# A change to a kernel

A Trainium2 kernel in raw Bass. Each change is traced through the code before it is run; then its result is given, and at the end why.

## The inputs

The reference program's inputs, by name, type and shape:

~~~text
x: float32 [1250, 768]
src: int32 [41250]
dst: int32 [41250]
L0_gnn_Wsrc: float32 [2, 768, 768]
L0_gnn_bsrc: float32 [2, 768]
L0_gnn_Wdst: float32 [2, 768, 768]
L0_gnn_bdst: float32 [2, 768]
L0_gnn_attn: float32 [2, 8, 96]
L0_gnn_ln_w: float32 [2, 768]
L0_gnn_ln_b: float32 [2, 768]
L0_gnn_on_w: float32 [768]
L0_gnn_on_b: float32 [768]
L0_mix_W_qkv: float32 [768, 2304]
L0_mix_b_qkv: float32 [2304]
L0_mix_W_out: float32 [768, 768]
L0_mix_b_out: float32 [768]
L0_ffn_in_weight: float32 [384, 768]
L0_ffn_in_bias: float32 [384]
L0_ffn_out_weight: float32 [384, 768]
~~~

## The kernel

This version passes the check below. Parts that the changes do not touch are left out, as marked.

~~~python
from contextlib import ExitStack, contextmanager
import concourse.bass as bass
from concourse import mybir
F32, BF16, I32 = mybir.dt.float32, mybir.dt.bfloat16, mybir.dt.int32
ALU, ACT, AX = mybir.AluOpType, mybir.ActivationFunctionType, mybir.AxisListType
P = 128
N, D, E = 1250, 768, 41250
LAYERS, H = 2, 8
HD = D // H
NT = -(-N // P)
FULL = N // P
LAST = N - FULL * P
KC = D // P
HALF = D // 2
HK = P // H
HW = HD + 1
# ... lines 17 to 19 left out
HM = 4
HH = H // HM
G = 4
ME = G * P
TILE_BITS = 7
UNROLL = 4
S = 32
QS = P // S
QS_BITS = 2
NS = NT * QS
TILES = (E + NS * (P - 1)) // P
NM = -(-TILES // G)
COLS = -(-NM * G // P)
# ... lines 33 to 42 left out
MIX_D = 64
# ... lines 44 to 46 left out
EP, ER = 125, E // 125
# ... lines 48 to 50 left out
    def __init__(self, engine, sem, at=0):
        self.engine, self.sem, self.at = engine, sem, at
    def __call__(self, instruction):
        self.at = self.at + 1
# ... lines 55 to 57 left out
    def sb(name, shape, dtype=F32):
        return ctx.enter_context(nc.sbuf_tensor(name, shape, dtype))
# ... lines 60 to 75 left out
class Norm:
    SIGNALS = ["stats_done", "order", "applied"]
    def __init__(self, sb, name, sems, count=NT):
# ... lines 79 to 97 left out
    def scales(self, step):
# ... lines 99 to 103 left out
        step(dve.tensor_tensor(self.dev[:], means, self.mean[:].unsqueeze(2).broadcast_to([P, n, 4]), ALU.subtract))
# ... lines 105 to 115 left out
    def apply(self, dve, data, gain, offset):
        if gain is None:
            with dve.Fori(0, NT) as t:
                dve.tensor_scalar(rows_of(data, t), rows_of(data, t), self.mean[:, bass.ds(t, 1)], self.rstd[:, bass.ds(t, 1)],
                                  ALU.subtract, ALU.mult).then_inc(self.applied, 1)
            dve.wait_ge(self.applied, NT)
        else:
            with dve.Fori(0, NT) as t:
                dve.scalar_tensor_tensor(rows_of(data, t), rows_of(data, t), self.mean[:, bass.ds(t, 1)], gain[:],
                                         ALU.subtract, ALU.mult).then_inc(self.applied, 1)
# ... lines 126 to 130 left out
def load_and_norm(x, nc, nodes, ident, iota_p, node_of, iota_row, row_valid, head_mask, head_rows, quarter_mask, **_):
    with ExitStack() as ctx:
# ... lines 133 to 136 left out
        with nc.Block() as block:
# ... lines 138 to 143 left out
            def _(pool):
                pool.memset(ident[:], 0.0).then_inc(made, 1)
                pool.memset(row_valid[:], 1.0).then_inc(made, 1)
                pool.wait_ge(made, 2)
                pool.affine_select(out=ident[:], in_=ident[:], compare_op=ALU.not_equal, fill=1.0, base=0,
# ... lines 149 to 161 left out
            def _(dve):
                dve.memset(nodes[:, FULL, :], 0.0).then_inc(pad_zero, 1)
                dve.wait_ge(made, 4)
                dve.tensor_reduce(head_mask[:], by_head(ident[:]), AX.XY, ALU.add).then_inc(pad_zero, 1)
                quarters = ident[:].rearrange("p (j a m) -> p j a m", j=QS, m=HM)[:, :, 0:HH, :]
# ... lines 167 to 170 left out
                dve.tensor_copy(head_rows[:].rearrange("p (m d) -> p m d", m=HM), head_of[:].unsqueeze(2).broadcast_to([P, HM, S])).then_inc(pad_zero, 1)
# ... lines 172 to 174 left out
def pad_and_check(src, dst, nc, src_pad, dst_pad, unsorted, **_):
    with ExitStack() as ctx:
        sb = allocator(nc, ctx)
        zeros = sb("pc_zeros", [1, ME], I32)
        here_i, next_i = sb("pc_here_i", [EP, ER], I32), sb("pc_next_i", [EP, ER], I32)
        here, after, falls = sb("pc_here", [EP, ER]), sb("pc_after", [EP, ER]), sb("pc_falls", [EP, ER])
# ... lines 181 to 184 left out
        with nc.Block() as block:
# ... lines 186 to 205 left out
            def _(dve):
# ... lines 207 to 210 left out
                step(dve.tensor_copy(after[:], next_i[:]))
                step(dve.tensor_tensor(falls[:], here[:], after[:], ALU.is_gt))
# ... lines 213 to 321 left out
        at = j * NM
# ... lines 323 to 327 left out
def index_edges(dst, nc, ident, iota_p, node_of, iota_row, src_index, dst_local, first_dst, still_first, block_of, sum_of,
                src_pad, dst_pad, local_rows, global_rows, run_flags, block_list, **_):
    with ExitStack() as ctx:
        sb = allocator(nc, ctx)
        before = sb("ix_before", [1, 1])
        dst_i, dst_f, junk = sb("ix_dst_i", [EP, ER], I32), sb("ix_dst_f", [EP, ER]), sb("ix_junk", [EP, ER])
        count, ones = sb("ix_count", [EP, NS]), sb("ix_ones", [EP, P])
        start = sb("ix_start", [P, NS + 1])
        first = sb("ix_first", [P, NS + 1])
        size, size_i, none = sb("ix_size", [P, NS]), sb("ix_size_i", [P, NS], I32), sb("ix_none", [P, NS])
        tile_no, step_to = sb("ix_tile_no", [P, COLS]), sb("ix_step", [P, NS - 1])
        passed, part = sb("ix_passed", [P, COLS, NS - 1]), sb("ix_part", [P, COLS, NS - 1])
        quarter = sb("ix_quarter", [P, COLS], I32)
        blk, blk_i, shift = sb("ix_blk", [P, COLS]), sb("ix_blk_i", [P, COLS], I32), sb("ix_shift", [P, COLS])
# ... lines 342 to 349 left out
        spare = sb("ix_spare", [1, G])
# ... lines 351 to 357 left out
        with nc.Block() as block:
            @block.sync
            def _(sp):
# ... lines 361 to 370 left out
                sp.dma_start(block_of[:].rearrange("o (m j) -> o m j", j=G), block_list[0:G * NM].rearrange("(o j m) -> o m j", o=1, j=G),
# ... lines 372 to 387 left out
            def _(pe):
                pe.wait_ge(counted, 1)
                pe.matmul(ps[:, 0, 0:NS], ones[:], count[:], start=True, stop=True).then_inc(summed, 1)
                pe.wait_ge(cols_ready, 2)
                for c in range(COLS):
                    for k, what in enumerate((rows[:, c, 0, :], local[:, c, :])):
                        pe.transpose(ps[:, 1 + k, c * P:(c + 1) * P], what, ident[:]).then_inc(summed, 1)
# ... lines 395 to 400 left out
            def _(dve):
# ... lines 402 to 406 left out
                dve.memset(first[:, 0:1], 0.0).then_inc(order, 1)
# ... lines 408 to 411 left out
                for b in range(NS):
# ... lines 413 to 416 left out
                step(dve.tensor_copy(start[:, 1:], ps[:, 0, 0:NS]))
                step(dve.tensor_tensor(size[:], start[:, 1:], start[:, 0:NS], ALU.subtract))
# ... lines 419 to 422 left out
                step(dve.tensor_tensor_scan(first[:, 1:], none[:], size[:], 0.0, ALU.add, ALU.add))
                step(dve.tensor_tensor(passed[:], over(first[:, 1:NS], COLS), tile_no[:].unsqueeze(2).broadcast_to([P, COLS, NS - 1]), ALU.is_le))
# ... lines 425 to 431 left out
                step(dve.tensor_tensor(step_to[:], first[:, 1:NS], first[:, 0:NS - 1], ALU.subtract))
                step(dve.tensor_scalar(step_to[:], step_to[:], float(-P), None, ALU.mult))
                step(dve.tensor_tensor(step_to[:], step_to[:], start[:, 1:NS], ALU.add))
                step(dve.tensor_tensor(step_to[:], step_to[:], start[:, 0:NS - 1], ALU.subtract))
                step(dve.tensor_tensor(part[:], passed[:], over(step_to[:], COLS), ALU.mult))
                step(dve.tensor_reduce(base[:], part[:], AX.X, ALU.add))
                step(dve.tensor_scalar(shift[:], tile_no[:], float(P), None, ALU.mult))
                step(dve.tensor_tensor(base[:], base[:], shift[:], ALU.add))
# ... lines 440 to 442 left out
                step(dve.tensor_tensor(step_to[:], start[:, 2:], start[:, 1:NS], ALU.subtract))
# ... lines 444 to 446 left out
                step(dve.tensor_tensor(valid[:], end[:], base[:], ALU.subtract))
                step(dve.tensor_scalar(shift[:], blk[:], float(-S), 1.0, ALU.mult, ALU.add))
# ... lines 449 to 455 left out
                step(dve.tensor_tensor(local[:], rows[:, :, 1, :], shift[:].unsqueeze(2).broadcast_to([P, COLS, P]), ALU.add))
# ... lines 457 to 469 left out
                step(dve.tensor_copy(row[:].rearrange("p m j -> p (m j)"), block_of[:]))
# ... lines 471 to 474 left out
                step(dve.tensor_scalar(spare[:], iota_row[0:1, 0:G], float(NS - 1), None, ALU.add))
                step(dve.tensor_tensor(diff[:], spare[:].unsqueeze(1).broadcast_to([1, NM, G]), row[:], ALU.subtract))
# ... lines 477 to 479 left out
                step(dve.tensor_copy(sum_of[:], row[:].rearrange("p m j -> p (m j)")))
# ... lines 481 to 489 left out
def persistent(nc, sb):
    def dram(name, shape, dtype=F32):
        return nc.dram_tensor(name, shape, dtype).ap()
    return dict(
        nc=nc,
        ident=sb("ident", [P, P]),
# ... lines 496 to 500 left out
        head_rows=sb("head_rows", [P, P]),
        quarter_mask=sb("quarter_mask", [P, 2, G * HH]),
        row_valid=sb("row_valid", [P, NT]),
        src_index=sb("src_index", [P, NM + UNROLL, G], I32),
        dst_local=sb("dst_local", [P, NM, G], BF16),
        block_of=sb("block_of", [1, NM * G], I32),
        sum_of=sb("sum_of", [1, NM * G], I32),
# ... lines 508 to 523 left out
def project(layer, Wsrc, bsrc, Wdst, bdst, attn, dst_rows, sems, nc, ident, nodes, table, **_):
    with ExitStack() as ctx:
        sb = allocator(nc, ctx)
        weights = [sb(f"pr_w{s}", [P, KC, D]) for s in range(2)]
# ... lines 528 to 535 left out
        turned = ctx.enter_context(nc.psum_tensor("pr_turned", [P, 2 * BANK], F32))
# ... lines 537 to 547 left out
        with nc.Block() as block:
            @block.sync
            def _(sp):
# ... lines 551 to 553 left out
                for s, (w, loaded) in enumerate(((Wsrc, src_w_loaded), (Wdst, dst_w_loaded))):
                    sp.dma_start(weights[s][:], w.rearrange("l k n -> (l k) n")[bass.ds(layer * D, D), :]
# ... lines 556 to 598 left out
            def _(pe):
                def turn(t, b):
                    pe.wait_ge(node_ready, t + 1)
                    pe.wait_ge(node_t_ready, t + 1)
                    for c in range(KC):
                        last = pe.transpose(turned[:, c * P:(c + 1) * P], node[b][:, c * P:(c + 1) * P], ident[:])
# ... lines 605 to 613 left out
                def tile(t, b, more=True):
                    pe.wait_ge(node_t_ready, t + 2)
                    product(t, b, weights[0], src_w_loaded, src_ps, src_taken, src_done)
                    if more:
                        turn(t + 1, 1 - b)
                    product(t, b, weights[1], dst_w_loaded, dst_ps, dst_taken, dst_done)
# ... lines 620 to 623 left out
                turn(0, 0)
# ... lines 625 to 628 left out
                tile(NT - 1, 1, more=False)
            @block.vector
            def _(dve):
# ... lines 632 to 640 left out
                with dve.Fori(0, NT // 2) as i:
                    for b in range(2):
# ... lines 643 to 645 left out
                        for row, ps, offset, taken, done in ((src_row[b], src_ps, bias[0], src_taken, src_done),
                                                             (dst_row, dst_ps, bias[1], dst_taken, dst_done)):
                            dve.wait_ge(done, t + 1)
                            for half in range(2):
                                heads = slice(half * H // 2, (half + 1) * H // 2)
                                step(dve.tensor_tensor(by_head(row[:, 0:D])[:, heads], ps[:, half, 0:HALF].rearrange("p (h g r) -> p h g r", h=H // 2, r=QUAD),
# ... lines 652 to 658 left out
                                dve.sem_inc(row_ready, 1)
                        for s in range(SPLIT - 1):
                            dve.wait_ge(split_done, 3 * t + s + 1)
                            step(dve.tensor_tensor(dst_row[:], dst_row[:], parts[b][:, s, :], ALU.subtract))
                            dve.sem_inc(split_ready, 1)
                        dve.wait_ge(split_done, 3 * t + 3)
BANKS = 4
SCANS = 4
ADDS = 2 * G
EXPS = 1 + G
TAIL = 3
LOOPS = (NM - TAIL) // UNROLL
assert LOOPS * UNROLL + TAIL == NM
def landed(layer, b, rounds):
    return 16 * G * (layer * len(range(b, NM, UNROLL)) + rounds)
def places_of(nc, engine, places, m, macros, count=NS):
    return nc.values_load_multi_w_load_instructions(places[0:1, bass.ds(m * G, macros * G)], engines=(engine,), min_val=0, max_val=count - 1,
                                                    skip_runtime_bounds_check_because="a count of the blocks before the last one, or a spare one")[1]
def macro(i, k):
    return i * UNROLL + k, k % UNROLL, i + k // UNROLL
def attend(layer, sums, table, attn, local_rows, global_rows, run_flags, src_index, dst_local, first_dst, still_first, block_of, sum_of,
           iota_row, node_of, ident, head_mask, head_rows, quarter_mask, dst_rows, sems, nc, **_):
    with ExitStack() as ctx:
        sb = allocator(nc, ctx)
        rows = [sb(f"at_rows{b}", [P, G, TX]) for b in range(UNROLL)]
        index = [sb(f"at_index{b}", [P, G], I32) for b in range(UNROLL)]
        place = [sb(f"at_place{b}", [SP_ROWS, ME], BF16) for b in range(UNROLL)]
        relu = [sb(f"at_relu{c}", [P, ME]) for c in range(KC)]
# ... lines 687 to 693 stand in the diff
        lined = sb("at_lined", [P, G, S])
        spread = sb("at_spread", [P, G, H, S])
# ... lines 696 to 702 stand in the diff
        total = [ctx.enter_context(nc.psum_tensor(f"at_total{b}", [P, BANK], F32)) for b in range(2)]
        (attn_loaded, attn_turned, attn_ready, cleared, index_ready, index_seen, place_ready, turned_done, bent, heads_done, scanned,
         raised, dropped, turned_back, weights_ready, lined_ready, spread_ready, totalled, added, firsts, ends_loaded, merge_ready, merged,
         merge_seen) = names = [nc.alloc_semaphore("at_" + s) for s in (
             "attn_loaded", "attn_turned", "attn_ready", "cleared", "index_ready", "index_seen", "place_ready", "turned_done", "bent",
             "heads_done", "scanned", "raised", "dropped", "turned_back", "weights_ready", "lined_ready", "spread_ready", "totalled", "added",
             "firsts", "ends_loaded", "merge_ready", "merged", "merge_seen")]
        gathered = [nc.alloc_semaphore(f"at_gathered{b}") for b in range(UNROLL)]
        local_loaded = [nc.alloc_semaphore(f"at_local_loaded{b}") for b in range(UNROLL)]
        flags_loaded = [nc.alloc_semaphore(f"at_flags_loaded{b}") for b in range(UNROLL)]
        sems += [*names, *local_loaded, *flags_loaded]
        def chunk(b, c):
            return (b * KC + c) % BANKS
        def head_row(j):
            return heads[j * S:j * S + H, 0:P]
        def part(j):
            return total[j // 2][:, j % 2 * HH * HX:(j % 2 + 1) * HH * HX].rearrange("p (k d) -> p k d", k=HH)
        with nc.Block() as block:
            @block.sync
            def _(sp):
                for c in range(KC):
                    sp.dma_start(attn_rows[c:c + 1, :], attn.rearrange("l h d -> (l h d)")[bass.ds(layer * D, D)]
                                 .rearrange("(h c g r) -> c g h r", c=KC, g=HK // QUAD, r=QUAD)[c:c + 1]).then_inc(attn_loaded, 16)
                def load_local(m, b):
                    sp.dma_start(place[b][:], local_rows[bass.ds(m, 1)].rearrange("o j e -> o (j e)").broadcast_to([SP_ROWS, ME])).then_inc(local_loaded[b], 16)
                def load_flags(m, b):
                    sp.dma_start(flags[b][:].rearrange("p k e -> p (k e)"),
                                 run_flags[bass.ds(m, 1)].rearrange("o j f -> (o j) f").unsqueeze(1).broadcast_to([G, S, 2 * P])).then_inc(flags_loaded[b], 16)
                def reload(m, b):
                    sp.wait_ge(turned_done, m * KC + KC)
                    load_local(m + UNROLL, b)
                    sp.wait_ge(scanned, m * SCANS + (SCANS + 2))
                    load_flags(m + UNROLL, b)
                for b in range(UNROLL):
                    load_local(b, b)
                    load_flags(b, b)
                for j in range(G):
                    quarter, first, last = slice(j * S, (j + 1) * S), 1 + j * NM * P, (j + 1) * NM * P
                    sp.dma_start(cont_b[quarter], run_flags[0:1, j, 0:1].broadcast_to([S, 1])).then_inc(ends_loaded, 16)
                    for k, at in enumerate((first, last)):
                        sp.dma_start(ends[quarter, k:k + 1], global_rows[at:at + 1].rearrange("(o e) -> o e", o=1).broadcast_to([S, 1])).then_inc(ends_loaded, 16)
                with sp.Fori(0, LOOPS - 1) as i:
                    for b in range(UNROLL):
                        reload(i * UNROLL + b, b)
                for m in range((LOOPS - 1) * UNROLL, NM - UNROLL):
                    reload(m, m % UNROLL)
            @block.gpsimd
            def _(pool):
                def gather(m, b, paced=True):
                    pool.wait_ge(index_ready, m + 1)
                    for j in range(G):
                        if paced and j == 1:
                            pool.wait_ge(scanned, (m - 3) * SCANS + (SCANS + 1))
                        if paced and j == 2:
                            pool.wait_ge(scanned, (m - 3) * SCANS + (SCANS + 3))
                        if paced and j == 3:
                            pool.wait_ge(spread_ready, m - 2)
                        pool.sem_inc(index_seen, 1)
                        pool.indirect_dma_start(rows[b][:, j, :], None, table,
                                                bass.IndirectOffsetOnAxis(index[b][:, j:j + 1], 0)).then_inc(gathered[b], 16)
                for b in range(UNROLL):
                    gather(b, b, paced=False)
                with pool.Fori(1, LOOPS) as i:
                    for b in range(UNROLL):
                        gather(i * UNROLL + b, b)
                for m in range(LOOPS * UNROLL, NM):
                    gather(m, m % UNROLL)
                for b in range(UNROLL):
                    pool.wait_ge(gathered[b], landed(layer, b, len(range(b, NM, UNROLL))))
            @block.scalar
            def _(act):
                def bend(m, b, c, first=False):
                    if not first:
                        act.wait_ge(heads_done, m)
                    act.wait_ge(turned_done, m * KC + (c + 1))
                    act.activation(relu[c][:], turned[chunk(b, c)][:], ACT.Relu).then_inc(bent, 1)
# ... lines 779 to 803 stand in the diff
                act.sem_inc(bent, BANKS)
                slot(macro(0, 0), None, first=True)
                slot(macro(0, 1), macro(0, 0))
                with act.Fori(0, LOOPS) as i:
                    for b in range(UNROLL):
                        slot(macro(i, b + 2), macro(i, b + 1))
                slot(macro(LOOPS, 2), macro(LOOPS, 1))
                slot(None, macro(LOOPS, 2))
                act.wait_ge(merged, 1)
                for j in range(1, G):
                    act.activation(merge[:, j], back[:, 0:2 * G * HH].rearrange("p (s j k) -> p j s k", s=2, j=G)[:, j], ACT.Exp,
                                   scale=first_dst[:, j:j + 1]).then_inc(merge_seen, 1)
            @block.tensor
            def _(pe):
                def turn_chunk(m, b, round, at, c):
                    if c == 0:
                        pe.wait_ge(gathered[b], landed(layer, b, round + 1))
                        pe.wait_ge(place_ready, m + 1)
                    pe.wait_ge(bent, m * KC + (c + 1))
                    for j in range(G):
                        into = turned[chunk(b, c)][:, j * P:(j + 1) * P]
                        pe.matmul(into, dst_rows[:, bass.ds(at[j], 1), c * P:(c + 1) * P].rearrange("p o d -> p (o d)"),
                                  place[b][:, j * P:(j + 1) * P], start=True, stop=False)
                        last = pe.matmul(into, rows[b][:, j, c * P:(c + 1) * P], ident[:],
                                         is_transpose=True, start=False, stop=True)
# ... lines 829 to 834 stand in the diff
                        pe.wait_ge(bent, m * KC + (BANKS + c + 1))
                        for j in range(G):
                            last = pe.matmul(head_row(j), attn_mask[:, c, :], relu[c][:, j * P:(j + 1) * P], start=False, stop=c == KC - 1)
# ... lines 838 to 847 stand in the diff
                    pe.wait_ge(added, m * ADDS + (pair + 1) * ADDS // 2)
                    for j in (2 * pair, 2 * pair + 1):
                        for h in range(H):
# ... lines 851 to 889 stand in the diff
                pe.matmul(back[:, 0:2 * G * HH], head_rows[:], gap[:].rearrange("p s k -> p (s k)"), start=True, stop=True).then_inc(merged, 1)
            @block.vector
            def _(dve):
                def build_place(m, b, round):
                    dve.wait_ge(local_loaded[b], 16 * (round + 1))
                    dve.tensor_scalar(place[b][:], place[b][:], node_of[0:SP_ROWS], None, ALU.is_equal).then_inc(place_ready, 1)
                def line_up(m, fresh):
                    if not fresh:
                        dve.wait_ge(spread_ready, m)
                    dve.tensor_tensor(lined[:], over(iota_row[:, 0:S], G),
# ... lines 900 to 918 stand in the diff
                    dve.tensor_tensor(spread[:], lined[:].unsqueeze(2).broadcast_to([P, G, H, S]),
                                      weight[:].rearrange("p (j h) -> p j h", j=G).unsqueeze(3).broadcast_to([P, G, H, S]), ALU.mult).then_inc(spread_ready, 1)
                def add_total(m, b, j, at):
                    dve.wait_ge(totalled, m * 2 + (j // 2 + 1))
                    if j == 0:
                        dve.wait_ge(weights_ready, m * EXPS + 2 * EXPS)
                        dve.wait_ge(added, m * ADDS + ADDS)
                    into = sums[:, bass.ds(at[j], 1), :].rearrange("p o (k d) -> p (o k) d", k=HH)
                    for k in range(HH):
                        dve.scalar_tensor_tensor(into[:, k], into[:, k], factor[b % 2][:, j, k:k + 1], part(j)[:, k, 0:HW],
# ... lines 929 to 954 stand in the diff
                dve.memset(sums[:], 0.0).then_inc(cleared, 1)
                dve.memset(heads[:, 0:P], 0.0).then_inc(cleared, 1)
                dve.memset(left[1][:], -FAR).then_inc(cleared, 1)
                dve.memset(first_max[:], -FAR).then_inc(cleared, 1)
                step = Link(dve, cleared, 4)
                dve.wait_ge(attn_turned, 1)
                step(dve.tensor_scalar(attn_col[:], back[:, 0:KC], 1.0 - SLOPE, None, ALU.mult))
# ... lines 962 to 980 stand in the diff
                step(dve.tensor_copy(cont[:], cont_b[:]))
                step(dve.tensor_tensor(single[:], ends[:, 0:1], ends[:, 1:2], ALU.not_equal))
                step(dve.tensor_scalar(single[:], single[:], -FAR, None, ALU.mult))
                carry = left[(NM - 1) % 2]
                for j in range(1, G):
                    here, there = slice((j - 1) * S, j * S), slice(j * S, (j + 1) * S)
                    if j == 1:
                        step(dve.tensor_copy(reached[there], carry[here, P - 1:P]))
                    else:
                        step(dve.scalar_tensor_tensor(apart[here], known[here], single[here], carry[here, P - 1:P], ALU.add, ALU.max))
                        step(dve.tensor_copy(reached[there], apart[here]))
                    step(dve.tensor_tensor(known[there], reached[there], cont[there], ALU.add))
                step(dve.tensor_tensor(apart[:], known[:], first_max[:], ALU.subtract))
                step(dve.tensor_scalar(gap[:].rearrange("p s k -> p (s k)"), quarter_mask[:].rearrange("p s k -> p (s k)"), apart[:], 0.0, ALU.mult, ALU.max))
                dve.sem_inc(merge_ready, 1)
                dve.wait_ge(merge_seen, G - 1)
                dve.wait_ge(added, NM * ADDS + ADDS)
                at = places_of(nc, mybir.EngineType.DVE, block_of, 0, 1)
                for j in range(1, G):
# ... lines 1000 to 1009 stand in the diff
    with ExitStack() as ctx:
        sb = allocator(nc, ctx)
        norm = Norm(sb, "norm1", [nc.alloc_semaphore(s) for s in Norm.names("norm1")])
        gain, offset = sb("el_gain", [P, D]), sb("el_offset", [P, D])
        bend = [sb(f"el_bend{b}", [P, NT // 2 * HH, HD]) for b in range(2)]
        moved = sb("el_moved", [P, NT, D])
        inverse = sb("el_inverse", [P, NS * HH])
        loaded, order, mean_ready, below, exp_done, elu_done, first_moved, last_moved, added = names = [nc.alloc_semaphore("el_" + s) for s in (
            "loaded", "order", "mean_ready", "below", "exp_done", "elu_done", "first_moved", "last_moved", "added")]
        sems += [*names, norm.stats_done, norm.order, norm.applied]
        UNITS, PART = 2 * QS, NT // 2
        MOVES = HM * 16
        heads = moved[:].rearrange("p t (g m d) -> p (t g) m d", g=HH, m=HM)
        means = sums[:].rearrange("p s (g d) -> p (s g) d", g=HH)
        def rows_at(u):
            at = (u % QS * NT + u // QS * PART) * HH
            return slice(at, at + PART * HH)
        with nc.Block() as block:
            @block.sync
            def _(sp):
                sp.dma_start(gain[:], ln_w[bass.ds(layer, 1), :].broadcast_to([P, D])).then_inc(loaded, 16)
                sp.dma_start(offset[:], ln_b[bass.ds(layer, 1), :].broadcast_to([P, D])).then_inc(loaded, 16)
                for u in range(UNITS):
                    q, at = u % QS, u // QS * PART * HH
                    sp.wait_ge(elu_done, u + 3)
                    for m in range(HM):
                        sp.dma_start(heads[q * S:(q + 1) * S, at:at + PART * HH, m, :],
                                     means[m * S:(m + 1) * S, rows_at(u), 0:HD]).then_inc(first_moved if u < QS else last_moved, 16)
            @block.scalar
            def _(act):
                for u in range(UNITS):
                    act.wait_ge(mean_ready, u + 1)
                    act.wait_ge(elu_done, u + 1)
                    act.activation(bend[u % 2][:], means[:, rows_at(u), 0:HD], ACT.Relu, scale=-1.0).then_inc(below, 1)
                    act.wait_ge(below, u + 1)
                    act.activation(bend[u % 2][:], bend[u % 2][:], ACT.Exp, scale=-1.0).then_inc(exp_done, 1)
            @block.vector
            def _(dve):
                step = Link(dve, order)
                step(dve.tensor_scalar(inverse[:], means[:, 0:NS * HH, HD], TINY, None, ALU.max))
                step(dve.reciprocal(inverse[:], inverse[:]))
                def average(u):
                    features = means[:, rows_at(u), 0:HD]
                    dve.tensor_tensor(features, features, inverse[:, rows_at(u)].unsqueeze(2)
                                      .broadcast_to([P, PART * HH, HD]), ALU.mult).then_inc(mean_ready, 1)
                def elu(u):
                    features = means[:, rows_at(u), 0:HD]
                    dve.wait_ge(exp_done, u + 1)
                    dve.scalar_tensor_tensor(features, features, 0.0, bend[u % 2][:], ALU.max, ALU.add).then_inc(elu_done, 1)
# ... lines 1059 to 1072 left out
def attention_layers(Wsrc, bsrc, Wdst, bdst, attn, ln_w, ln_b, k):
    nc, sems = k["nc"], []
    with nc.Fori(0, LAYERS) as layer:
        with ExitStack() as ctx:
            with ExitStack() as inner:
                dst_rows = inner.enter_context(nc.sbuf_tensor("dst_rows", [SP_ROWS, NS, D], BF16, side="right"))
                project(layer, Wsrc, bsrc, Wdst, bdst, attn, dst_rows, sems, **k)
                sums = allocator(nc, ctx)("sums", [P, NS + G - 1, HH * HW])
# ... lines 1081 to 1087 left out
def mix(x, W_qkv, b_qkv, W_out, b_out, on_b, nc, ident, nodes, row_valid, x_mix, **_):
    W_KV = 2 * D
    with ExitStack() as ctx:
        sb = allocator(nc, ctx)
# ... lines 1092 to 1094 left out
        with ExitStack() as inner:
# ... lines 1096 to 1101 left out
            turned = inner.enter_context(nc.psum_tensor("mx_turned", [P, 2 * BANK], F32))
# ... lines 1103 to 1110 left out
            with nc.Block() as block:
# ... lines 1112 to 1117 left out
                def _(act):
# ... lines 1119 to 1126 left out
                    def key_exp(t):
                        act.wait_ge(low_ready, t + 1)
                        act.activation(key_low[:], key_low[:], ACT.Exp).then_inc(exp_done, 1)
# ... lines 1130 to 1143 left out
                def _(pe):
                    def turn(t, b):
                        pe.wait_ge(node_ready, t + 1)
                        pe.wait_ge(turned_free, t + 1)
                        for c in range(KC):
                            last = pe.transpose(turned[:, c * P:(c + 1) * P], node[b][:, c * P:(c + 1) * P], ident[:])
# ... lines 1150 to 1166 left out
                    def tile(t, b, first=False, final=False):
                        pe.wait_ge(node_t_ready, t + 1)
                        product(t, b, 0, key_ps, key_taken, key_done)
                        if not final:
                            turn(t + 1, 1 - b)
# ... lines 1172 to 1174 left out
                        if not first:
                            keys_by_values(t - 1, 1 - b)
                    pe.sem_inc(node_t_free, 2)
                    turn(0, 0)
                    pe.wait_ge(w_loaded, 32)
                    tile(0, 0, first=True)
# ... lines 1181 to 1186 left out
                def _(dve):
# ... lines 1188 to 1194 left out
                    def add_kv(t, step):
                        dve.wait_ge(kv_done, t + 1)
                        into = kv[:].rearrange("p (s a) d -> p s (a d)", s=2)
                        step(dve.tensor_tensor(into, kv_ps[:, :, 0:3 * (P + 1)], into, ALU.add))
                        dve.sem_inc(kv_taken, 1)
                    def tile(t, b, first=False):
                        step = Link(dve, order, 0) if first else Link(dve, order, t * STEPS - 1)
# ... lines 1202 to 1218 left out
                        if not first:
                            add_kv(t - 1, step)
                    tile(0, 0, first=True)
# ... lines 1222 to 1227 left out
        with ExitStack() as inner:
# ... lines 1229 to 1244 left out
            with nc.Block() as block:
# ... lines 1246 to 1289 left out
                def _(act):
                    with act.Fori(0, PAIRS // 2) as i:
                        for b in range(2):
                            f = i * 2 + b
                            for n, (at, size) in enumerate(CUTS):
                                r = (b * CH + n) % 2
                                act.wait_ge(q_low, f * CH + n + 1)
                                act.activation(low[r][:, 0:size], low[r][:, 0:size], ACT.Exp).then_inc(q_exp, 1)
                @block.vector
                def _(dve):
# ... lines 1300 to 1314 left out
                    def pairs(i, final=False):
                        for b in range(2):
                            f = i * 2 + b
                            step = Link(dve, order2, f * STEPS + 2)
                            for a in range(0, P, MIX_D):
                                head = kv[a:a + MIX_D, bass.ds(f, 1), :].rearrange("p o d -> p (o d)")
                                step(dve.tensor_copy(pair_kv[b][a:a + MIX_D, a:a + MIX_D], head[:, a:a + MIX_D]))
                                step(dve.tensor_copy(pair_sum[b][a:a + MIX_D, a:a + MIX_D], head[:, P:P + 1].broadcast_to([MIX_D, MIX_D])))
# ... lines 1323 to 1399 left out
PARTS = ((0, 3), (3, 3), (6, 4))
def finish(on_w, in_weight, in_bias, out_weight, out, nc, ident, nodes, x_mix, **_):
    with ExitStack() as ctx:
        sb = allocator(nc, ctx)
# ... lines 1404 to 1409 left out
        shift = sb("fi_shift", [P, NT])
        node_t = [sb(f"fi_node_t{b}", [P, KC, P]) for b in range(2)]
        hidden = [sb(f"fi_hidden{b}", [P, HC, P]) for b in range(2)]
        turned = ctx.enter_context(nc.psum_tensor("fi_turned", [P, 2 * BANK], F32))
        hidden_ps = [ctx.enter_context(nc.psum_tensor(f"fi_hidden_ps{b}", [P, BANK], F32)) for b in range(2)]
        out_ps = [ctx.enter_context(nc.psum_tensor(f"fi_out_ps{b}", [P, 2, BANK], F32)) for b in range(2)]
        (gain_loaded, w_in_loaded, w_out_loaded, w_turned, w_ready, stats_done, order, applied, scaled, node_ready, turned_done, node_t_ready,
         hidden_done, hidden_ready, out_done, added, stored) = ctx.enter_context(signals(nc, ["fi_" + s for s in (
             "gain_loaded", "w_in_loaded", "w_out_loaded", "w_turned", "w_ready", "stats_done", "order", "applied", "scaled", "node_ready",
# ... lines 1419 to 1421 left out
        with nc.Block() as block:
# ... lines 1423 to 1440 left out
            def _(act):
                def normalize(g):
                    first, n = PARTS[g]
                    act.wait_ge(scaled, g + 1)
                    for t in range(first, first + n):
                        act.activation(nodes[:, t, :], y[:, t, :], ACT.Identity, bias=shift[:, t:t + 1],
                                       scale=norm_y[g].rstd[:, t - first:t - first + 1]).then_inc(node_ready, 1)
# ... lines 1448 to 1475 left out
            def _(pe):
                def turn(t):
# ... lines 1478 to 1480 left out
                    for c in range(KC):
                        last = pe.transpose(turned[:, c * P:(c + 1) * P], nodes[:, t, c * P:(c + 1) * P], ident[:])
# ... lines 1483 to 1502 left out
                for c in range(HC):
                    if c:
                        pe.wait_ge(w_ready, c)
                    for n in range(KC):
                        last = pe.transpose(turned[:, n * P:(n + 1) * P], w_in_rows[:, c, n * P:(n + 1) * P], ident[:])
                    last.then_inc(w_turned, 1)
                pe.wait_ge(w_ready, HC)
                turn(0)
                turn(1)
                hide(0)
                pe.wait_ge(w_out_loaded, 32)
                for t in range(NT):
                    if t + 2 < NT:
                        turn(t + 2)
# ... lines 1517 to 1520 left out
            def _(dve):
                step, seen = Link(dve, order), Link(dve, stats_done)
                def measure(norm, data, first):
                    for t in range(norm.count):
                        for half in range(2):
                            dve.bn_stats(norm.stats[:, 2 * t + half, :], data[:, first + t, half * HALF:(half + 1) * HALF]).then_inc(stats_done, 1)
# ... lines 1527 to 1529 left out
                def sum_up(g):
                    first, n = PARTS[g]
# ... lines 1532 to 1534 left out
                    for t in range(n):
                        dve.scalar_tensor_tensor(nodes[:, first + t, :], nodes[:, first + t, :], norm_h[g].mean[:, t:t + 1], gain[:],
                                                 ALU.subtract, ALU.mult).then_inc(applied, 1)
                    for t in range(n):
                        dve.wait_ge(applied, 2 * first + t + 1)
                        dve.scalar_tensor_tensor(y[:, first + t, :], nodes[:, first + t, :], norm_h[g].rstd[:, t:t + 1], y[:, first + t, :],
                                                 ALU.mult, ALU.add).then_inc(applied, 1)
                    dve.wait_ge(applied, 2 * (first + n))
                def scale(g):
                    first, n = PARTS[g]
                    measure(norm_y[g], y, first)
                    step(dve.scalar_tensor_tensor(shift[:, first:first + n], norm_y[g].mean[:], -1.0, norm_y[g].rstd[:], ALU.mult, ALU.mult))
                    dve.sem_inc(scaled, 1)
# ... lines 1548 to 1593 left out
~~~

## The check

Each version is built for the chip and then run in the instruction-level simulator with its race detector on. The run must end, and the outputs must be finite and agree with the reference within bounds. A version can fail by a data race, a semaphore race, a deadlock, NaN or inf, wrong values, a read of memory that it has not written, or a refusal by the build. The simulator fills memory that was never written with NaN and refuses most reads of bytes that still belong to an earlier tile.

## Change 1, to the kernel above

~~~diff
--- before.py
+++ after.py
@@ -687,7 +687,7 @@
         attn_col, attn_mask, attn_rows = sb("at_attn_col", [P, KC]), sb("at_attn_mask", [P, KC, H]), sb("at_attn_rows", [KC, P])
         flags = [sb(f"at_flags{b}", [P, 2, P], BF16) for b in range(UNROLL)]
         left = [sb(f"at_left{b}", [P, P]) for b in range(2)]
-        right = sb("at_right", [P, P])
+        right, shifted = sb("at_right", [P, P]), sb("at_shifted", [P, P])
         rise, drop, first_max = sb("at_rise", [P, 1]), sb("at_drop", [P, G * HH]), sb("at_first_max", [P, 1])
         weight = sb("at_weight", [P, G * H])
         factor = [sb(f"at_factor{b}", [P, G, HH]) for b in range(2)]
@@ -696,7 +696,7 @@
         reached, known, apart = sb("at_reached", [P, 1]), sb("at_known", [P, 1]), sb("at_apart", [P, 1])
         cont_b, cont, single, ends = sb("at_cont_b", [P, 1], BF16), sb("at_cont", [P, 1]), sb("at_single", [P, 1]), sb("at_ends", [P, 2])
         gap, merge = sb("at_gap", [P, 2, G * HH]), sb("at_merge", [P, G, 2, HH])
-        scaled = [sb(f"at_scaled{k}", [P, HW]) for k in range(HH)]
+        scaled = [spread[:].rearrange("p j h d -> p (j h d)")[:, k * HW:(k + 1) * HW] for k in range(HH)]
         turned = [ctx.enter_context(nc.psum_tensor(f"at_turned{c}", [P, BANK], F32)) for c in range(BANKS)]
         heads = ctx.enter_context(nc.psum_tensor("at_heads", [P, BANK], F32))
         back = ctx.enter_context(nc.psum_tensor("at_back", [P, BANK], F32))
@@ -779,25 +779,29 @@
                 def drops(m, b):
                     act.wait_ge(scanned, m * SCANS + (SCANS + 2))
                     act.activation(rise[:], left[(b + 1) % 2][:, P - 1:P], ACT.Identity, bias=right[:, 0:1], scale=-1.0).then_inc(raised, 1)
-                    act.wait_ge(raised, m + 1)
+                    act.wait_ge(raised, m + 2)
                     act.activation(drop[:], quarter_mask[:, 0], ACT.Relu, scale=rise[:]).then_inc(dropped, 1)
-                def exponents(m, b):
-                    act.wait_ge(turned_back, m + 1)
+                def weights(m):
+                    act.wait_ge(turned_back, 2 * m + 1)
                     act.activation(weight[:].rearrange("p (j h) -> p j h", j=G), back[:, 0:P].rearrange("p (j r) -> p j r", j=G)[:, :, 0:H],
                                    ACT.Exp).then_inc(weights_ready, 1)
+                def factors(m, b):
+                    act.wait_ge(turned_back, 2 * m + 2)
                     for j in range(G):
-                        act.activation(factor[b % 2][:, j, :], back[:, P + j * HH:P + (j + 1) * HH], ACT.Exp,
+                        act.activation(factor[b % 2][:, j, :], heads[:, P + j * HH:P + (j + 1) * HH], ACT.Exp,
                                        scale=first_dst[:, bass.ds(m * G + j, 1)]).then_inc(weights_ready, 1)
                 def slot(turn, head, first=False, fresh=False):
                     if turn:
-                        for c in range(3):
-                            bend(turn[0], turn[1], c, first)
+                        bend(turn[0], turn[1], 0, first)
+                        bend(turn[0], turn[1], 1, first)
                     if head:
                         drops(head[0], head[1])
+                        weights(head[0])
                     if turn:
+                        bend(turn[0], turn[1], 2, first)
                         bend(turn[0], turn[1], 3, first)
                     if head:
-                        exponents(head[0], head[1])
+                        factors(head[0], head[1])
                     if turn:
                         bend(turn[0], turn[1], 4, first)
                         bend(turn[0], turn[1], 5, first)
@@ -829,6 +833,7 @@
                     last.then_inc(turned_done, 1)
                 def sum_heads(m, b):
                     pe.wait_ge(scanned, m * SCANS + SCANS)
+                    pe.wait_ge(weights_ready, m * EXPS + EXPS)
                     for j in range(G):
                         pe.matmul(head_row(j), rows[b][:, j, D + 1::QUAD], ident[:], start=True, stop=False)
                     for c in range(KC):
@@ -838,10 +843,10 @@
                     last.then_inc(heads_done, 1)
                 def turn_back(m):
                     pe.wait_ge(weights_ready, m * EXPS + EXPS)
+                    pe.wait_ge(scanned, m * SCANS + (SCANS + 3))
+                    pe.transpose(back[:, 0:P], shifted[:], ident[:]).then_inc(turned_back, 1)
                     pe.wait_ge(dropped, m + 1)
-                    pe.wait_ge(scanned, m * SCANS + 2 * SCANS)
-                    pe.matmul(back[:, P:P + G * HH], head_rows[:], drop[:], start=True, stop=True)
-                    pe.transpose(back[:, 0:P], right[:], ident[:]).then_inc(turned_back, 1)
+                    pe.matmul(heads[:, P:P + G * HH], head_rows[:], drop[:], start=True, stop=True).then_inc(turned_back, 1)
                 def messages(m, b, pair):
                     if pair == 0:
                         pe.wait_ge(spread_ready, m + 1)
@@ -851,39 +856,33 @@
                             last = pe.matmul(part(j)[h % HM * S:(h % HM + 1) * S, h // HM, :], spread[:, j, h, :],
                                              rows[b][:, j, :].rearrange("p (g h r) -> p h g r", h=H, r=QUAD)[:, h], start=True, stop=True)
                     last.then_inc(totalled, 1)
-                def slot(turn, head, message, at=None):
+                def slot(turn, head, message):
                     if turn:
-                        turn_chunk(*turn, at, 0)
+                        at = places_of(nc, mybir.EngineType.PE, block_of, turn[0], 1)
                     if message:
                         for pair in range(2):
                             messages(message[0], message[1], pair)
                     if head:
                         sum_heads(head[0], head[1])
                     if turn:
-                        for c in range(1, 4):
+                        for c in range(3):
                             turn_chunk(*turn, at, c)
                     if head:
                         turn_back(head[0])
                     if turn:
-                        for c in range(4, KC):
+                        for c in range(3, KC):
                             turn_chunk(*turn, at, c)
-                def load(m, macros):
-                    at = places_of(nc, mybir.EngineType.PE, block_of, m, macros)
-                    return [at[k * G:(k + 1) * G] for k in range(macros)]
                 pe.sem_inc(weights_ready, EXPS)
                 pe.sem_inc(added, ADDS)
                 pe.wait_ge(attn_loaded, 16 * KC)
                 pe.transpose(back[:, 0:KC], attn_rows[:], ident[0:KC, 0:KC]).then_inc(attn_turned, 1)
                 pe.wait_ge(attn_ready, 1)
-                at = load(0, 2)
-                slot(macro(0, 0), None, None, at[0])
-                slot(macro(0, 1), macro(0, 0), None, at[1])
+                slot(macro(0, 0), None, None)
+                slot(macro(0, 1), macro(0, 0), None)
                 with pe.Fori(0, LOOPS) as i:
-                    at = load(i * UNROLL + 2, UNROLL)
                     for b in range(UNROLL):
-                        slot(macro(i, b + 2), macro(i, b + 1), macro(i, b), at[b])
-                at = load(LOOPS * UNROLL + 2, 1)
-                slot(macro(LOOPS, 2), macro(LOOPS, 1), macro(LOOPS, 0), at[0])
+                        slot(macro(i, b + 2), macro(i, b + 1), macro(i, b))
+                slot(macro(LOOPS, 2), macro(LOOPS, 1), macro(LOOPS, 0))
                 slot(None, macro(LOOPS, 2), macro(LOOPS, 1))
                 slot(None, None, macro(LOOPS, 2))
                 pe.wait_ge(merge_ready, 1)
@@ -900,19 +899,18 @@
                                       rows_of(dst_local, m).unsqueeze(2).broadcast_to([P, G, S]), ALU.is_equal).then_inc(lined_ready, 1)
                 def scan_left(m, b, round):
                     dve.wait_ge(heads_done, m + 1)
+                    dve.wait_ge(raised, m + 1)
                     dve.wait_ge(flags_loaded[b], 16 * (round + 1))
                     dve.tensor_tensor_scan(left[b % 2][:], flags[b][:, 0, :], heads[:, 0:P], left[(b + 1) % 2][:, P - 1:P],
                                            ALU.add, ALU.max).then_inc(scanned, 1)
                 def scan_right(m, b):
                     dve.wait_ge(scanned, m * SCANS + (SCANS + 1))
                     dve.tensor_tensor_scan(right[:, ::-1], flags[b][:, 1, ::-1], left[b % 2][:, ::-1], -FAR, ALU.add, ALU.max).then_inc(scanned, 1)
+                def shift(m):
+                    dve.wait_ge(scanned, m * SCANS + (SCANS + 2))
+                    dve.tensor_tensor(shifted[:], heads[:, 0:P], right[:], ALU.subtract).then_inc(scanned, 1)
                 def first_maximum(m):
-                    dve.wait_ge(scanned, m * SCANS + (SCANS + 2))
                     dve.scalar_tensor_tensor(first_max[:], right[:, 0:1], still_first[:, bass.ds(m, 1)], first_max[:], ALU.add, ALU.max).then_inc(scanned, 1)
-                def shift(m):
-                    dve.wait_ge(scanned, m * SCANS + (SCANS + 3))
-                    dve.wait_ge(raised, m + 1)
-                    dve.tensor_tensor(right[:], heads[:, 0:P], right[:], ALU.subtract).then_inc(scanned, 1)
                 def spread_out(m, b):
                     dve.wait_ge(lined_ready, m + 1)
                     dve.wait_ge(weights_ready, m * EXPS + (EXPS + 1))
@@ -929,26 +927,23 @@
                                                  ALU.mult, ALU.add).then_inc(added, 1)
                 def copy_index(m, b):
                     dve.tensor_copy(index[b][:], rows_of(src_index, m)).then_inc(index_ready, 1)
-                def slot(turn, head, message, after=None, at=None, fresh=False, more=False):
+                def slot(head, message, after=None, fresh=False, more=False):
+                    if message:
+                        at = places_of(nc, mybir.EngineType.DVE, sum_of, message[0], 1, NS + G - 1)
                     if after:
                         build_place(*after)
                     if head:
                         line_up(head[0], fresh)
                     if message:
-                        add_total(message[0], message[1], 0, at)
-                        add_total(message[0], message[1], 1, at)
+                        for j in range(G):
+                            add_total(message[0], message[1], j, at)
                     if more:
-                        dve.wait_ge(totalled, message[0] * 2 + 2)
                         copy_index(message[0] + UNROLL, message[1])
                     if head:
                         scan_left(*head)
                         scan_right(head[0], head[1])
+                        shift(head[0])
                         first_maximum(head[0])
-                        shift(head[0])
-                    if message:
-                        add_total(message[0], message[1], 2, at)
-                        add_total(message[0], message[1], 3, at)
-                    if head:
                         spread_out(head[0], head[1])
                 for b in range(UNROLL):
                     copy_index(b, b)
@@ -962,19 +957,18 @@
                 for c in range(KC):
                     step(dve.tensor_scalar(attn_mask[:, c, :], head_mask[:], attn_col[:, c:c + 1], None, ALU.mult))
                 dve.sem_inc(scanned, SCANS)
+                dve.sem_inc(raised, 1)
                 dve.sem_inc(attn_ready, 1)
                 for m in range(2):
                     build_place(*macro(0, m))
-                slot(macro(0, 0), None, None, macro(0, 2))
-                slot(macro(0, 1), macro(0, 0), None, None, fresh=True)
+                slot(None, None, macro(0, 2))
+                slot(macro(0, 0), None, None, fresh=True)
                 with dve.Fori(0, LOOPS) as i:
-                    at = places_of(nc, mybir.EngineType.DVE, sum_of, i * UNROLL, UNROLL, NS + G - 1)
                     for b in range(UNROLL):
-                        slot(macro(i, b + 2), macro(i, b + 1), macro(i, b), macro(i, b + 3), at[b * G:(b + 1) * G], more=True)
-                at = places_of(nc, mybir.EngineType.DVE, sum_of, LOOPS * UNROLL, TAIL, NS + G - 1)
-                slot(macro(LOOPS, 2), macro(LOOPS, 1), macro(LOOPS, 0), None, at[0:G])
-                slot(None, macro(LOOPS, 2), macro(LOOPS, 1), None, at[G:2 * G])
-                slot(None, None, macro(LOOPS, 2), None, at[2 * G:3 * G])
+                        slot(macro(i, b + 1), macro(i, b), macro(i, b + 3), more=True)
+                slot(macro(LOOPS, 1), macro(LOOPS, 0))
+                slot(macro(LOOPS, 2), macro(LOOPS, 1))
+                slot(None, macro(LOOPS, 2))
                 step = Link(dve, firsts)
                 dve.wait_ge(ends_loaded, 16 * 3 * G)
                 step(dve.memset(known[:], 0.0))
@@ -1000,10 +994,10 @@
                     spare = sums[:, NS + j - 1, :].rearrange("p (k d) -> p k d", k=HH)
                     into = sums[:, bass.ds(at[j], 1), :].rearrange("p o (k d) -> p (o k) d", k=HH)
                     for k in range(HH):
-                        dve.tensor_scalar(scaled[k][:], spare[:, k], merge[:, j, 0, k:k + 1], None, ALU.mult).then_inc(firsts, 1)
+                        dve.tensor_scalar(scaled[k], spare[:, k], merge[:, j, 0, k:k + 1], None, ALU.mult).then_inc(firsts, 1)
                     dve.wait_ge(firsts, step.at + HH)
                     for k in range(HH):
-                        dve.scalar_tensor_tensor(into[:, k], into[:, k], merge[:, j, 1, k:k + 1], scaled[k][:], ALU.mult, ALU.add).then_inc(firsts, 1)
+                        dve.scalar_tensor_tensor(into[:, k], into[:, k], merge[:, j, 1, k:k + 1], scaled[k], ALU.mult, ALU.add).then_inc(firsts, 1)
                     step.at += 2 * HH
                     dve.wait_ge(firsts, step.at)
 def end_layer(layer, sums, ln_w, ln_b, sems, nc, nodes, **_):
~~~

### Trace

1. Hunks in order.
- SBUF: adds `shifted` [P, P]; `scaled[k]` become views of `spread`, columns k·97 to (k+1)·97.
- ScalarE: `drops` waits `raised >= m + 2`; `exponents` splits into `weights` (`turned_back >= 2m+1`, reads `back`) and `factors` (`turned_back >= 2m+2`, reads `heads[:, P:...]`); slot order is bend 0,1, drops, weights, bend 2,3, factors, bend 4,5.
- TensorE: `sum_heads` adds a `weights_ready` wait; `turn_back` transposes `shifted` into `back`, then writes the drop matmul into `heads[:, P:P+8]`, two increments.
- TensorE slot: `at` per macro; order is messages, sum_heads, chunks 0-2, turn_back, chunks 3-5.
- VectorE: `scan_left` waits `raised >= m+1`; `shift` writes `shifted`, comes before `first_maximum`, which loses its wait; the four `add_total` precede the scans; the `totalled` wait before `copy_index` goes; `raised` gets a preload of 1.
- Tail: `scaled[k]` indexing.

2. Constants: NS = 40, TILES = (41250 + 5080)//128 = 361, NM = 91, LOOPS = 22, HH = 2, HW = 97, EXPS = 5, SCANS = 4. `scanned` after head m: left 4m+5, right 4m+6, shift 4m+7, first_maximum 4m+8. `weights_ready`: 5m+6 after weights(m), 5m+10 after factors(m).

3. `raised`. Preload 1, rise(m) brings it to m+2, which `act.wait_ge(raised, m + 2)` matches. scan_left(m) waits m+1, meaning rise(m-1) is done. rise(m-1) reads `left[m%2]` and `right`, which scan_left(m) and scan_right(m) overwrite, so both are ordered. At m = 0 the preload meets it.

4. Does rise(m) race on `right`? It waits 4m+6 (scan_right). `shift` now only reads `right`. Closed by that wait.

5. `first_maximum(m)` without a wait. It follows `shift`, whose wait on 4m+6 has been passed on the same queue, so scan_right(m) is complete. `first_max` from m-1: `scan_right(m)` waited 4m+5, and TensorE's `sum_heads(m)` waited 4m+4, seen through `heads_done`. Ordered. Shift and first_maximum increment with no wait between; the only waiters on 4m+7 are `turn_back` and the gather. The Trainium skill (PSUM — Partial Sum Buffer) calls the VectorE queue strict FIFO; it gives issue order, and completion order is not stated, so this stays a small doubt for C. The two touch no common written bytes.

6. Does scan_right(m+1) overwrite `right` while first_maximum(m) reads it? It waits 4m+9, which needs all earlier increments. Closed.

7. `shifted`. Written by shift(m) before the transpose, which waits 4m+7. Overwrite by shift(m+1): needs `heads_done >= m+2`; `sum_heads(m+1)` waited `weights_ready >= 5m+10`, which follows weights(m), which waited for the transpose at 2m+1. Ordered.

8. `heads` is one PSUM tensor [P, BANK], one bank, all four quadrants. New accesses: TensorE writes columns 128-135 in `turn_back(m)`, ScalarE reads them in factors(m). VectorE reads `heads[:, 0:P]` in scan_left(m) and shift(m). The Trainium skill (PSUM — Partial Sum Buffer) states that two engines on one bank and quadrant collide even on disjoint columns, reads included. Each pair:
- drop matmul(m) against shift(m): `pe.wait_ge(scanned, m*SCANS + SCANS + 3)` precedes it, ordered.
- factors(m) against shift(m): through `turned_back` 2m+2, ordered.
- sum_heads(m+1) against factors(m): the new wait 5(m+1)+5 = 5m+10, ordered.
- scan_left(m+1) against factors(m): through `heads_done`, ordered.
- drop matmul(m+1) against factors(m): `turn_back` waits 5m+10.
No pair is open.

9. Written-bits. The drop matmul has `start=True` and clears the bank's bits, not data, after the head group ended with `stop`. `sum_heads` restarts each quadrant with `start=True` on 8 partitions at j·32, then accumulates. Rows outside the heads keep the memset 0.0. Values unchanged.

10. `back`. Transpose(m) waits 5m+5 (factors(m-1), after weights(m-1)); weights(m) reads after 2m+1. The merge matmul into `back[:, 0:16]` follows `merge_ready`, after the last spread_out waited weights(90). Ordered.

11. Deadlock, TensorE slot (turn m+1, head m, message m-1) against ScalarE slot (turn m+1, head m). Chunk c of macro M waits `bent >= 6M + c + 1`, that is global bend 6M+c-4 done (preload 4). Chunks 0-2 of m+1 need bends 2-4 of m: previous slot. ScalarE bends 0,1 of m+1 need `heads_done >= m+1` and chunks 0,1: issued before `turn_back`. drops(m) needs scan_right(m); weights(m) needs the transpose, which needs shift(m); the drop matmul needs `dropped`, given before weights. Chunk 3 needs bend 5 of m, chunk 4 bend 0 of m+1, chunk 5 bend 1 of m+1: all earlier than weights. bend 3 needs chunk 3, after the drop matmul, which does not wait on bend 3. No cycle.

12. VectorE slot (head m, message m-1): line_up(m) waits `spread_ready >= m`; add_total(m-1) waits `totalled` from messages(m-1), which need spread_out(m-1), previous slot, and `weights_ready >= 5m+5`, factors(m-1), previous ScalarE slot. scan_left(m) needs sum_heads(m), which needs 4m+4 and 5m+5. spread_out(m) needs weights(m). TensorE chunk 0 of m+1 precedes `turn_back(m)` and needs `place_ready >= m+2` (built two slots earlier) and gather(m+1), paced on `scanned` and `spread_ready` of macro m-2 and `index_ready >= m+2`, copied in the slot of message m-3. All earlier. Tail: macros 88, 89, 90 line up on all three engines.

13. Removed `totalled` wait before `copy_index(m+4)`. add_total j = 2 already waits `totalled >= 2m+2` just before it. messages(m) follow chunk 0 of m, which waited `gathered`, so `index[b]` was consumed and `rows[b]` is free for gather(m+4) through `index_ready`. sum_heads(m) and the chunks of m precede messages(m), and matmuls complete in order per the Trainium skill (TensorE: Matmul & The Clock Gate). Covered.

14. `weight` and `factor`. weights(m+1) overwrites `weight` read by spread_out(m): transpose(m+1) needs shift(m+1), after scan_left(m+1), after sum_heads(m+1), after messages(m), which waited `spread_ready >= m+1`. Ordered. factors(m+2) overwrites `factor[m%2]` read by add_total(m): messages(m+1) pair 1 waits `added >= 8(m+1)+8`, all adds of m, before turn_back(m+2). `drop` overwrite by drops(m+1) follows factors(m), which waited on the matmul. Closed.

15. spread_out(m) overwriting `spread` read by messages(m-1): add_total waits on `totalled` earlier in the slot. `scaled` in `spread`: 194 of 1024 columns; written after `added >= NM*ADDS + ADDS`, so after the last messages; read after the `firsts` wait. Written before read.

16. Build. `shifted` adds 512 B, `scaled` frees 776 B per partition. `places_of` now loads 4 values per macro instead of 16 per trip, with `sum_of` indices up to 90·4+3 = 363 < 364. Register handling in the builder is not printed.

17. Weighing. No certain fault is found. The riskiest new access is ScalarE's read of `heads[:, P:]` in the bank shared with `sum_heads` and the scans, closed by `pe.wait_ge(weights_ready, m * EXPS + EXPS)` in `sum_heads`. The residual doubts are the unwaited pair of `scanned` increments and the per-macro loads. The version is expected to pass.

Verdict before the run: it passes the check (chance of passing: 77 in 100).

### Result

The version passed the check.

## Why change 1 passed

A near version failed with a data race:

~~~text
PsumBankConflict: PSUM bank conflict (core 0): PE WRITE(at_back) and the earlier Activation READ(at_back) both use PSUM bank 5, partitions 0-31, and nothing orders them: the earlier instruction is Activation instruction #130 and engine PE is only synchronized with Activation instructions through #129.
Prior Instruction I-3810 : ACT Activation wait:S[at_turned_back]>=1 out=[dt.float32@at_weight_set:[[32, 128], [1, 32]]] in=[dt.float32@at_back_set:[[512, 128], [32, 4], [1, 8]], 0, 1, 0] func=ActivationFunctionType.Exp  update:S[at_weights_ready]++1
[cut]
~~~

From that version to this one:

~~~diff
--- before.py
+++ after.py
@@ -789,5 +789,5 @@
                     act.wait_ge(turned_back, 2 * m + 2)
                     for j in range(G):
-                        act.activation(factor[b % 2][:, j, :], back[:, P + j * HH:P + (j + 1) * HH], ACT.Exp,
+                        act.activation(factor[b % 2][:, j, :], heads[:, P + j * HH:P + (j + 1) * HH], ACT.Exp,
                                        scale=first_dst[:, bass.ds(m * G + j, 1)]).then_inc(weights_ready, 1)
                 def slot(turn, head, first=False, fresh=False):
@@ -834,4 +834,5 @@
                 def sum_heads(m, b):
                     pe.wait_ge(scanned, m * SCANS + SCANS)
+                    pe.wait_ge(weights_ready, m * EXPS + EXPS)
                     for j in range(G):
                         pe.matmul(head_row(j), rows[b][:, j, D + 1::QUAD], ident[:], start=True, stop=False)
@@ -846,5 +847,5 @@
                     pe.transpose(back[:, 0:P], shifted[:], ident[:]).then_inc(turned_back, 1)
                     pe.wait_ge(dropped, m + 1)
-                    pe.matmul(back[:, P:P + G * HH], head_rows[:], drop[:], start=True, stop=True).then_inc(turned_back, 1)
+                    pe.matmul(heads[:, P:P + G * HH], head_rows[:], drop[:], start=True, stop=True).then_inc(turned_back, 1)
                 def messages(m, b, pair):
                     if pair == 0:
~~~

The easiest place to break was the bank of `back`. The new `turn_back` signals right after `pe.transpose(back[:, 0:P], shifted[:], ident[:])`, so `weights(m)`, released at `turned_back >= 2 * m + 1`, reads `back` while TensorE goes on to the drop matmul. That matmul waits only for `dropped`, which ScalarE gives before `weights`.

The near version aimed this matmul at `back[:, P:P + G * HH]`. The message names the ScalarE `Exp` into `at_weight` waiting `at_turned_back >= 1`; the TensorE write is cut off and is likely the drop matmul. The deciding rule comes from the Trainium skill (PSUM — Partial Sum Buffer): two engines on one bank and quadrant collide even on disjoint columns. The message agrees. The original kernel also had both writes in `back`, protected by one increment after both.

This version writes the matmul to `heads[:, P:P + G * HH]` and `factors` reads there, so `back` gets no TensorE write until the next `turn_back`, which waits `weights_ready >= 5m + 10`. The added wait in `sum_heads` keeps its next writes to `heads` behind `factors(m)`; a version without that wait alone was not run.

On a chip. No chip run of this version is shown, and a pass in the simulator leaves that open.

The trace in hindsight. The forecast was right. Step 8 decided it, ordering the new engine pairs in the bank of `heads`; step 10 closed `back` but never said why the drop matmul had to leave it. Step 12 is false in "built two slots earlier": the VectorE slot of head m builds the place of macro m+2, so in the loop the place of m+1 is built one slot earlier, in the slot of head m-1, which still comes in time. Its gather(m+1) clause holds: the wait is `spread_ready >= m - 1`, met by spread_out(m-2), and "message m-3" is right too. Step 16 rested on unprinted register handling and step 14 on the printed `added` wait. The pass settles, for the build and simulator only, the unwaited `scanned` pair of step 5 and the per-macro loads.

To carry over. When one completion signal after two TensorE writes is split into two, check whether the reader released by the first shares a PSUM bank and quadrant with the second write; disjoint columns do not separate them. If the second write moves to another bank, order it and its reader against every user of that bank.
